# Zero matmuls on TensorE while the constants load, and a new order of head and middle work in the scan layer

A Trainium2 kernel in raw Bass, reviewed for correctness before it was run.

## The reference

~~~python
import numpy as np
import jax
import jax.numpy as jnp
def _softmax(x, axis=-1):
    return jax.nn.softmax(x, axis=axis)
def _gelu(x):
    return jax.nn.gelu(x, approximate=True)
def _silu(x):
    return jax.nn.silu(x)
def _sigmoid(x):
    return jax.nn.sigmoid(x)
def _layernorm(x, axis=-1, eps=1e-05):
    m = jnp.mean(x, axis=axis, keepdims=True)
    v = jnp.var(x, axis=axis, keepdims=True)
    return (x - m) / jnp.sqrt(v + eps)
def _scatter_add(tgt, idx, src, axis=0):
    return tgt.at[idx].add(src)
def _segment_sum(src, seg, n):
    return jax.ops.segment_sum(src, seg, n)
kernel_name = 'mk_macaron_d2_jaxref_r8_dedac5'
def setup_inputs(seed: int=0):
    np.random.seed(seed)
    _w = jnp.asarray
    def _L0_attn_setup():
        import jax, jax.numpy as jnp
        import numpy as np
        B, S, D = (2, 256, 128)
        NH, KVH = (16, 4)
        HD = D // NH
        ROPE_BASE = 10000.0
        def rotate_half(x):
            half = x.shape[-1] // 2
            x1, x2 = (x[..., :half], x[..., half:])
            return jnp.concatenate((-x2, x1), axis=-1)
        def rope_cache(seq_len, head_dim, base, dtype):
            half = head_dim // 2
            inv_freq = 1.0 / base ** (jnp.arange(half, dtype=jnp.float32) / max(1, half))
            t = jnp.arange(seq_len, dtype=jnp.float32)
            freqs = jnp.einsum('i,j->ij', t, inv_freq)
            emb = jnp.concatenate((freqs, freqs), axis=-1)
            cos = jnp.cos(emb)[None, None].astype(dtype)
            sin = jnp.sin(emb)[None, None].astype(dtype)
            return (sin, cos)
        key = jax.random.key(seed)
        ks = jax.random.split(key, 5)
        s = 0.02
        return {'x': jax.random.normal(ks[0], (B, S, D), dtype=jnp.float32), 'Wq': jax.random.normal(ks[1], (D, D), dtype=jnp.float32) * s, 'Wk': jax.random.normal(ks[2], (D, KVH * HD), dtype=jnp.float32) * s, 'Wv': jax.random.normal(ks[3], (D, KVH * HD), dtype=jnp.float32) * s, 'Wo': jax.random.normal(ks[4], (D, D), dtype=jnp.float32) * s}
    _L0_attn_in = _L0_attn_setup()
    def _L0_ffn_setup():
        import jax, jax.numpy as jnp
        import numpy as np
        D_MODEL = 128
        M = 64
        INNER = 16
        key = jax.random.key(seed)
        ks = jax.random.split(key, 9)
        def init(k, shape, fan_in):
            bound = 1.0 / np.sqrt(fan_in)
            return jax.random.uniform(k, shape, jnp.float32, -bound, bound)
        x = jax.random.normal(ks[0], (16, 512, D_MODEL), dtype=jnp.float32)
        Win = init(ks[1], (D_MODEL, M), D_MODEL)
        bin_ = init(ks[2], (M,), D_MODEL)
        W1 = init(ks[3], (M, INNER), 1)
        b1 = init(ks[4], (M, INNER), 1)
        W2 = init(ks[5], (M, INNER), INNER)
        b2 = init(ks[6], (M,), INNER)
        Wout = init(ks[7], (M, D_MODEL), M)
        bout = init(ks[8], (D_MODEL,), M)
        return {'x': x, 'Win': Win, 'bin_': bin_, 'W1': W1, 'b1': b1, 'W2': W2, 'b2': b2, 'Wout': Wout, 'bout': bout}
    _L0_ffn_in = _L0_ffn_setup()
    def _L1_attn_setup():
        import jax, jax.numpy as jnp
        import numpy as np
        B, T, D, P, ALPHA, PR = (4, 512, 128, 64, 4, 64)
        key = jax.random.key(seed)
        ks = jax.random.split(key, 9)
        g = lambda k, shape, scale: jax.random.normal(k, shape, jnp.float32) * scale
        return {'x': jax.random.normal(ks[0], (B, T, D), jnp.float32), 'W_toP': g(ks[1], (D, P), D ** (-0.5)), 'W_U': g(ks[2], (D, P, ALPHA), D ** (-0.5)), 'W_F': g(ks[3], (D, P), D ** (-0.5)), 'W_V': g(ks[4], (P, ALPHA), 1.0), 'W_lam': g(ks[5], (P, PR), P ** (-0.5)), 'B_mat': g(ks[6], (P, PR), P ** (-0.5)), 'C_mat': g(ks[7], (PR, P), PR ** (-0.5)), 'W_fromP': g(ks[8], (P, D), P ** (-0.5))}
    _L1_attn_in = _L1_attn_setup()
    def _L1_ffn_setup():
        import jax, jax.numpy as jnp
        import numpy as np
        NUM_EXPERTS = 8
        EXPERT_CAPACITY = 2.0
        DIM = 128
        HIDDEN_DIM = 512
        key = jax.random.key(seed)
        k_x, k_g, k_w1, k_w2 = jax.random.split(key, 4)
        n, t, d, f, e = (8, 128, DIM, HIDDEN_DIM, NUM_EXPERTS)
        x = jax.random.normal(k_x, (n, t, d), dtype=jnp.float32)
        gate_w = jax.random.normal(k_g, (e, d), dtype=jnp.float32) * 0.02
        w1 = jax.random.normal(k_w1, (e, d, f), dtype=jnp.float32) * 0.02
        w2 = jax.random.normal(k_w2, (e, f, d), dtype=jnp.float32) * 0.02
        return {'x': x, 'gate_w': gate_w, 'w1': w1, 'w2': w2}
    _L1_ffn_in = _L1_ffn_setup()
    _d = {'L0_attn_x': _L0_attn_in['x'], 'L0_attn_Wq': _L0_attn_in['Wq'], 'L0_attn_Wk': _L0_attn_in['Wk'], 'L0_attn_Wv': _L0_attn_in['Wv'], 'L0_attn_Wo': _L0_attn_in['Wo'], 'L0_ffn_Win': _L0_ffn_in['Win'], 'L0_ffn_bin_': _L0_ffn_in['bin_'], 'L0_ffn_W1': _L0_ffn_in['W1'], 'L0_ffn_b1': _L0_ffn_in['b1'], 'L0_ffn_W2': _L0_ffn_in['W2'], 'L0_ffn_b2': _L0_ffn_in['b2'], 'L0_ffn_Wout': _L0_ffn_in['Wout'], 'L0_ffn_bout': _L0_ffn_in['bout'], 'L1_attn_W_toP': _L1_attn_in['W_toP'], 'L1_attn_W_U': _L1_attn_in['W_U'], 'L1_attn_W_F': _L1_attn_in['W_F'], 'L1_attn_W_V': _L1_attn_in['W_V'], 'L1_attn_W_lam': _L1_attn_in['W_lam'], 'L1_attn_B_mat': _L1_attn_in['B_mat'], 'L1_attn_C_mat': _L1_attn_in['C_mat'], 'L1_attn_W_fromP': _L1_attn_in['W_fromP'], 'L1_ffn_gate_w': _L1_ffn_in['gate_w'], 'L1_ffn_w1': _L1_ffn_in['w1'], 'L1_ffn_w2': _L1_ffn_in['w2']}
    _x0 = _d['L0_attn_x']
    _d['L0_attn_x'] = jax.random.normal(jax.random.fold_in(jax.random.key(seed), 1), (16, 512, 128), dtype=_x0.dtype)
    del _x0
    return _d
def reference(L0_attn_x, L0_attn_Wq, L0_attn_Wk, L0_attn_Wv, L0_attn_Wo, L0_ffn_Win, L0_ffn_bin_, L0_ffn_W1, L0_ffn_b1, L0_ffn_W2, L0_ffn_b2, L0_ffn_Wout, L0_ffn_bout, L1_attn_W_toP, L1_attn_W_U, L1_attn_W_F, L1_attn_W_V, L1_attn_W_lam, L1_attn_B_mat, L1_attn_C_mat, L1_attn_W_fromP, L1_ffn_gate_w, L1_ffn_w1, L1_ffn_w2):
    def _L0_attn_ref(x, Wq, Wk, Wv, Wo):
        import jax, jax.numpy as jnp
        import numpy as np
        B, S, D = (2, 256, 128)
        NH, KVH = (16, 4)
        HD = D // NH
        ROPE_BASE = 10000.0
        def rotate_half(x):
            half = x.shape[-1] // 2
            x1, x2 = (x[..., :half], x[..., half:])
            return jnp.concatenate((-x2, x1), axis=-1)
        def rope_cache(seq_len, head_dim, base, dtype):
            half = head_dim // 2
            inv_freq = 1.0 / base ** (jnp.arange(half, dtype=jnp.float32) / max(1, half))
            t = jnp.arange(seq_len, dtype=jnp.float32)
            freqs = jnp.einsum('i,j->ij', t, inv_freq)
            emb = jnp.concatenate((freqs, freqs), axis=-1)
            cos = jnp.cos(emb)[None, None].astype(dtype)
            sin = jnp.sin(emb)[None, None].astype(dtype)
            return (sin, cos)
        bsz, seq_len, _ = x.shape
        scale = HD ** (-0.5)
        q = (x @ Wq).reshape(bsz, seq_len, NH, HD).transpose(0, 2, 1, 3)
        k = (x @ Wk).reshape(bsz, seq_len, KVH, HD).transpose(0, 2, 1, 3)
        v = (x @ Wv).reshape(bsz, seq_len, KVH, HD).transpose(0, 2, 1, 3)
        sin, cos = rope_cache(seq_len, HD, ROPE_BASE, q.dtype)
        q = q * cos + rotate_half(q) * sin
        k = k * cos + rotate_half(k) * sin
        rep = NH // KVH
        k = jnp.repeat(k, rep, axis=1)
        v = jnp.repeat(v, rep, axis=1)
        att = jnp.einsum('bhqd,bhkd->bhqk', q, k) * scale
        causal = jnp.tril(jnp.ones((seq_len, seq_len), dtype=bool))
        att = jnp.where(causal, att, jnp.finfo(att.dtype).min)
        att = jax.nn.softmax(att, axis=-1)
        y = jnp.einsum('bhqk,bhkd->bhqd', att, v)
        y = y.transpose(0, 2, 1, 3).reshape(bsz, seq_len, NH * HD)
        return y @ Wo
    def _L0_ffn_ref(x, Win, bin_, W1, b1, W2, b2, Wout, bout):
        import jax, jax.numpy as jnp
        import numpy as np
        D_MODEL = 128
        M = 64
        INNER = 16
        s = jnp.einsum('btd,dm->btm', x, Win) + bin_
        h = jax.nn.relu(s[..., None] * W1 + b1)
        g = jnp.einsum('btmh,mh->btm', h, W2) + b2
        out = jnp.einsum('btm,md->btd', g, Wout) + bout
        return out
    def _L1_attn_ref(x, W_toP, W_U, W_F, W_V, W_lam, B_mat, C_mat, W_fromP):
        import jax, jax.numpy as jnp
        import numpy as np
        B, T, D, P, ALPHA, PR = (4, 512, 128, 64, 4, 64)
        pre = jnp.einsum('btd,dp->btp', x, W_toP)
        U = jnp.einsum('btd,dpa->btpa', x, W_U)
        Fg = jax.nn.sigmoid(jnp.einsum('btd,dp->btp', x, W_F))
        Y = U * W_V
        t = Y.sum(-1) + pre
        lam = jax.nn.sigmoid(jnp.einsum('btp,pr->btr', Fg, W_lam))
        u_in = jnp.einsum('btp,pr->btr', t, B_mat)
        def step(s, inp):
            l, u = inp
            s = l * s + u
            return (s, s)
        s0 = jnp.zeros((x.shape[0], PR), x.dtype)
        _, s_seq = jax.lax.scan(step, s0, (lam.transpose(1, 0, 2), u_in.transpose(1, 0, 2)))
        s_seq = s_seq.transpose(1, 0, 2)
        t_tilde = t + jnp.einsum('btr,rp->btp', s_seq, C_mat)
        h = jnp.einsum('btp,pd->btd', t_tilde, W_fromP)
        return h
    def _L1_ffn_ref(x, gate_w, w1, w2):
        import jax, jax.numpy as jnp
        import numpy as np
        NUM_EXPERTS = 8
        EXPERT_CAPACITY = 2.0
        DIM = 128
        HIDDEN_DIM = 512
        n, t, d = x.shape
        e = gate_w.shape[0]
        k = int(EXPERT_CAPACITY * t / e)
        scores = jnp.einsum('ntd,ed->nte', x, gate_w)
        probs = jax.nn.softmax(scores, axis=-1)
        g, m = jax.lax.top_k(probs.transpose(0, 2, 1), k)
        batch_idx = jnp.arange(n)[:, None, None]
        xin = x[batch_idx, m]
        h = jnp.einsum('nekd,edf->nekf', xin, w1)
        h = jax.nn.gelu(h, approximate=False)
        h = jnp.einsum('nekf,efd->nekd', h, w2)
        out_tok = g[..., None] * h
        out = jnp.zeros((n, t, d), dtype=x.dtype).at[batch_idx, m].add(out_tok)
        return out
    x = L0_attn_x
    x = x + 0.5 * _L0_ffn_ref(_layernorm(x, axis=-1), L0_ffn_Win, L0_ffn_bin_, L0_ffn_W1, L0_ffn_b1, L0_ffn_W2, L0_ffn_b2, L0_ffn_Wout, L0_ffn_bout)
    x = x + _L0_attn_ref(_layernorm(x, axis=-1), L0_attn_Wq, L0_attn_Wk, L0_attn_Wv, L0_attn_Wo)
    x = x + 0.5 * _L0_ffn_ref(_layernorm(x, axis=-1), L0_ffn_Win, L0_ffn_bin_, L0_ffn_W1, L0_ffn_b1, L0_ffn_W2, L0_ffn_b2, L0_ffn_Wout, L0_ffn_bout)
    x = x + 0.5 * _L1_ffn_ref(_layernorm(x, axis=-1), L1_ffn_gate_w, L1_ffn_w1, L1_ffn_w2)
    x = x + _L1_attn_ref(_layernorm(x, axis=-1), L1_attn_W_toP, L1_attn_W_U, L1_attn_W_F, L1_attn_W_V, L1_attn_W_lam, L1_attn_B_mat, L1_attn_C_mat, L1_attn_W_fromP)
    x = x + 0.5 * _L1_ffn_ref(_layernorm(x, axis=-1), L1_ffn_gate_w, L1_ffn_w1, L1_ffn_w2)
    return x
_drawn_inputs = setup_inputs
def setup_inputs(seed=0):
    import zlib
    import numpy as np
    out = dict(_drawn_inputs(seed))
    spreads = {}
    factors = {'L0_attn_Wq': 8.0,
     'L0_attn_Wk': 8.0,
     'L0_attn_Wv': 5.475,
     'L0_attn_Wo': 5.554,
     'L0_ffn_bin_': 6.747,
     'L1_ffn_gate_w': 8.0,
     'L1_ffn_w1': 8.0,
     'L1_ffn_w2': 8.0}
    for name, (base, spread) in spreads.items():
        noise = np.random.default_rng([zlib.crc32(name.encode()), seed]).standard_normal(out[name].shape)
        drawn = base * np.exp(spread * noise) if base else spread * noise
        out[name] = jnp.asarray(drawn.astype(out[name].dtype))
    for name, factor in factors.items():
        out[name] = (out[name] * factor).astype(out[name].dtype)
    return out
~~~

## The kernel before

This version passed the check below.

Parts that the change does not touch are left out, as marked.

~~~python
from contextlib import ExitStack
import concourse.bass as bass
from concourse import mybir
F32 = mybir.dt.float32
BF16 = mybir.dt.bfloat16
U32 = mybir.dt.uint32
F32R = mybir.dt.float32r
ALU = mybir.AluOpType
ACT = mybir.ActivationFunctionType
AX = mybir.AxisListType
P = 128
NB = 16
T = 512
D = 128
C = T // P
EPS = 1e-5
NH, NKV = 16, 4
HD = D // NH
GH = NH // NKV
SCALE = HD ** -0.5
PARTS = 3
KQ = PARTS * PARTS * HD
KM = KQ + 2
MASKED = -1.0e38
M = 64
INNER = 16
HT = M * INNER // P
HV = {"qkv": 5, "gate": 4}
E = 8
F = 512
FC = F // P
K = 2 * T // E
PR = 64
W = 2
TURNS = NB // W
PACK = [("ident", P), ("win2", P), ("bin2", 1), ("w1p", HT), ("b1p", HT), ("w2p", HT), ("b2p", 1), ("wout2", D), ("pairsum", P),
        ("mhalf", W * C), ("wu", M * 4), ("wtop", M), ("maskf", P), ("gw", E), ("rowbase", 1),
        ("wq", D), ("wqs", D), ("wk", NKV * HD), ("wks", NKV * HD), ("wv", NKV * HD), ("wo", D)]
PACK_LATE = [("cosq", T), ("sinq", T), ("iota", T)]
def load_constants(nc, w, sb, sem, xres, x_in):
    h = {}
    for n, s, d in [
        ("nb1p", [P, HT], F32), ("w2d", [P, HT, M], F32), ("woutz", [P, W, D], F32), ("gbias", [P, len(HV)], F32),
        ("yrow", [P, D], F32), ("cosk", [W * NKV * HD, T], F32), ("sink", [W * NKV * HD, T], F32),
        ("identb", [P, P], BF16), ("maskb", [P, P], BF16),
        ("wtf", [P, P], F32), ("wlam", [P, PR], F32), ("bmat", [PR, PR], F32), ("wcw", [P, D], F32),
    ]:
        h[n] = sb(n, s, d)
    packs = []
    for name, columns in (("pack", PACK), ("pack_late", PACK_LATE)):
        pack, first = sb(name, [P, sum(c for _, c in columns)], F32), 0
        for n, c in columns:
            h[n] = pack[:, first:first + c]
            first += c
        packs.append((pack[:], w[name]))
    with ExitStack() as tmp:
        t = lambda n, s, d: tmp.enter_context(nc.sbuf_tensor(n, s, d))
        wout2, w2p, b2p, pairsum, wu, wtop = (h[n] for n in ("wout2", "w2p", "b2p", "pairsum", "wu", "wtop"))
        b1w2 = t("b1w2", [P, HT], F32)
        csum = t("csum", [P, len(HV)], F32)
        wv4 = t("wv4", [P, M * 4], F32)
        ct = t("ct", [PR, PR], F32)
        cps = tmp.enter_context(nc.psum_tensor("cps", [P, 512], F32))
        small_in = sem("small_in")
        fold, fold_mm, cast = sem("fold"), sem("fold_mm"), sem("cast")
        loads = [
            packs[0], (h["yrow"][:], w["bout"].to_broadcast([P, D])), (wv4[:], w["wv4"].to_broadcast([P, M * 4])),
            (h["wtf"][:, M:P], w["wf"]), (h["wlam"][PR:P, :], w["wlam"]), (h["bmat"][:], w["bmat"]),
            (ct[:], w["ct"]), (h["wcw"][0:PR, :], w["wfromp"]), packs[1], (h["cosk"][:], w["cosk"]), (h["sink"][:], w["sink"]),
        ]
        with nc.Block() as block:
            @block.sync
            def _(sp):
                def load_x(i):
                    sp.dma_start(xres[:, i * W:(i + 1) * W, :].rearrange("p n (c d) -> p n c d", c=C),
                                 w["x"][i * W:(i + 1) * W].rearrange("n (c p) d -> p n c d", p=P)).then_inc(x_in[i], 16)
                load_x(0)
                for dst, src in loads:
                    sp.dma_start(dst, src).then_inc(small_in, 16)
                for i in range(1, TURNS):
                    load_x(i)
                sp.wait_ge(small_in, 16 * len(loads))
            @block.vector
            def _(dve):
                v = nc.vector
                dve.wait_ge(small_in, 16 * len(loads))
                v.tensor_copy(h["identb"][:], h["ident"][:])
                v.tensor_copy(h["maskb"][:], h["maskf"][:])
                v.tensor_scalar(h["nb1p"][:], h["b1p"][:], -1.0, None, ALU.mult)
                for j in range(HT):
                    v.tensor_scalar(h["w2d"][:, j, :], pairsum[:, 0:M], w2p[:, j:j + 1], 0.5, ALU.mult, ALU.mult)
                v.memset(h["woutz"][:], 0.0).then_inc(cast, 1)
                dve.wait_ge(cast, 1)
                for b in range(W):
                    half = slice(b * M, (b + 1) * M)
                    v.tensor_copy(h["woutz"][half, b, :], wout2[half, :])
                v.tensor_scalar(h["yrow"][:], h["yrow"][:], 0.5, None, ALU.mult)
                v.tensor_tensor(b1w2[:], w2p[:], h["b1p"][:], ALU.mult).then_inc(fold, 1)
                dve.wait_ge(fold, 1)
                for x, made in enumerate(HV.values()):
                    part = v.tensor_reduce(csum[:, x:x + 1], b1w2[:, 0:made], AX.X, ALU.add)
                part.then_inc(fold, 1)
                dve.wait_ge(fold, 2)
                v.tensor_tensor(csum[:], csum[:], b2p[:].to_broadcast([P, len(HV)]), ALU.add).then_inc(fold, 1)
                v.tensor_tensor(wu[:], wu[:], wv4[:], ALU.mult).then_inc(fold, 1)
                dve.wait_ge(fold, 4)
                v.tensor_reduce(h["wtf"][:, 0:M], wu[:].rearrange("p (m a) -> p m a", a=4), AX.X, ALU.add).then_inc(fold, 1)
                dve.wait_ge(fold, 5)
                v.tensor_tensor(h["wtf"][:, 0:M], h["wtf"][:, 0:M], wtop[:], ALU.add)
                dve.wait_ge(fold_mm, 2)
                v.tensor_scalar(h["gbias"][:], cps[:, 0:len(HV)], 0.5, None, ALU.mult)
                v.tensor_copy(h["wcw"][PR:P, :], cps[PR:P, 128:256]).then_inc(cast, 1)
                dve.wait_ge(cast, 2)
            @block.tensor
            def _(pe):
                pe.wait_ge(small_in, 16 * len(loads))
                pe.wait_ge(fold, 3)
                pe.matmul(cps[:, 0:len(HV)], pairsum[:], csum[:], start=True, stop=True).then_inc(fold_mm, 1)
                pe.matmul(cps[PR:P, 128:256], ct[:], h["wcw"][0:PR, :], start=True, stop=True).then_inc(fold_mm, 1)
    return h
class Norm:
    def __init__(self, nc, name, sb, sem, h, xres):
        self.nc, self.h, self.xres = nc, h, xres
        self.stats = sb(name + "_stats", [P, W * C, 6], F32)
        self.mv = sb(name + "_mv", [P, W * C, 2], F32)
        self.vare = sb(name + "_vare", [P, W * C], F32)
        self.less = sb(name + "_less", [P, W * C], F32)
        self.rstd = sb(name + "_rstd", [P, W * C], F32)
        self.shift = sb(name + "_shift", [P, W * C], F32)
        self.xhat = [sb(f"{name}_xhat{b}", [P, T], F32) for b in range(W)]
        self.stats_done, self.mv_done = sem(name + "_stats_done"), sem(name + "_mv_done")
        self.var_done, self.rstd_done, self.shift_done = sem(name + "_var_done"), sem(name + "_rstd_done"), sem(name + "_shift_done")
        self.xhat_done = sem(name + "_xhat_done")
        self.dve_turn, self.pool_turn = sem(name + "_dve_turn"), sem(name + "_pool_turn")
    def statistics(self, dve, i):
        dve.sem_inc(self.dve_turn, 1)
        for b in range(W):
            for c in range(C):
                s = self.nc.vector.bn_stats(self.stats[:, b * C + c, :], self.xres[:, i * W + b, c * D:(c + 1) * D])
        s.then_inc(self.stats_done, 1)
    def aggregate(self, dve, i):
        after(dve, self.xhat_done, i * W)
        dve.wait_ge(self.stats_done, i + 1)
        dve.sem_inc(self.dve_turn, 1)
# ... lines 145 to 152 left out
    def root(self, pool, i):
        pool.wait_ge(self.var_done, i + 1)
        pool.sem_inc(self.pool_turn, 1)
        self.nc.gpsimd.tensor_tensor(self.rstd[:], self.vare[:], self.h["mhalf"][:], ALU.pow).then_inc(self.rstd_done, 1)
    def root_and_shift(self, pool, i):
        self.root(pool, i)
        pool.wait_ge(self.rstd_done, i + 1)
        pool.sem_inc(self.pool_turn, 1)
        self.nc.gpsimd.tensor_tensor(self.shift[:], self.less[:], self.rstd[:], ALU.mult).then_inc(self.shift_done, 1)
    def apply_dve(self, dve, i, xhat_used):
        dve.wait_ge(self.rstd_done, i + 1)
        after(dve, xhat_used, i * W)
        dve.sem_inc(self.dve_turn, 1)
        for b in range(W):
            for c in range(C):
                j = b * C + c
                s = self.nc.vector.tensor_scalar(
                    self.xhat[b][:, c * D:(c + 1) * D], self.xres[:, i * W + b, c * D:(c + 1) * D],
                    self.mv[:, j, 0:1], self.rstd[:, j:j + 1], ALU.subtract, ALU.mult)
            s.then_inc(self.xhat_done, 1)
    def apply(self, act, i):
        act.wait_ge(self.shift_done, i + 1)
        for b in range(W):
            for c in range(C):
                j = b * C + c
                s = self.nc.scalar.activation(
                    self.xhat[b][:, c * D:(c + 1) * D], self.xres[:, i * W + b, c * D:(c + 1) * D],
                    ACT.Identity, bias=self.shift[:, j:j + 1], scale=self.rstd[:, j:j + 1])
            s.then_inc(self.xhat_done, 1)
def moments(dve, norm, i):
    norm.statistics(dve, i)
    norm.aggregate(dve, i)
    norm.widen(dve, i)
class Gate:
    def __init__(self, nc, sb, sem, h, probs, bank):
# ... lines 188 to 194 left out
        self.probs_done = sem("probs_done")
    def tensor(self, pe, i, b, xhat_t):
        if b == 0:
            after(pe, self.read, i)
        for c in range(C):
            at = (b * C + c) * E
            mm = pe.matmul(self.bank[:, at:at + E], xhat_t[:, c * P:(c + 1) * P], self.h["gw"][:], start=True, stop=True)
        mm.then_inc(self.scored, 1)
    def keep(self, dve, i):
# ... lines 204 to 209 left out
    def softmax(self, dve):
# ... lines 211 to 221 left out
        dve.wait_ge(self.probs_done, 1)
def transpose_chunks(pe, out, src, ident):
    for c in range(C):
        last = pe.transpose(out[:, c * P:(c + 1) * P], src[:, c * P:(c + 1) * P], ident[:])
    return last
def after(eng, sem, value):
    if not (isinstance(value, int) and value <= 0):
        eng.wait_ge(sem, value)
def is_first(n):
    return isinstance(n, int) and n == 0
def pipeline(eng, turn):
# ... lines 233 to 245 left out
def mlp_layer(nc, sem, h, xres, tail_kind, name, x_in=None, q_dram=None, k_dram=None, v_all=None,
# ... lines 247 to 250 left out
    with ExitStack() as tmp:
        t = lambda n, s, d: tmp.enter_context(nc.sbuf_tensor(f"{name}_{n}", s, d))
        s = lambda n: sem(f"{name}_{n}")
        bank = lambda n: tmp.enter_context(nc.psum_tensor(f"{name}_{n}_ps", [P, T], F32))
# ... lines 255 to 271 left out
        if qkv:
            KR = NKV * HD
            TILES = [(f"q{b}", P) for b in range(W)] + [("k", W * KR)]
            NT = len(TILES)
            OUT = [16] * W + [16 * W * PARTS]
# ... lines 277 to 285 left out
            EARLY, LATE = range(NT), range(NT, NT + 2)
# ... lines 287 to 289 left out
        with nc.Block() as block:
            @block.sync
            def _(sp):
# ... lines 293 to 296 left out
                with sp.Fori(0, TURNS) as i:
# ... lines 298 to 307 left out
                    else:
                        for b in range(W):
                            sp.wait_ge(norm2.xhat_done, i * W + b + 1)
                            sp.dma_start(xn_dram[bass.ds((i * W + b) * T, T), :].rearrange("(c p) d -> p c d", p=P),
                                         norm2.xhat[b][:].rearrange("p (c d) -> p c d", c=C)).then_inc(xn_out[b], 16)
                if qkv:
                    for x in range(NT):
# ... lines 315 to 319 left out
            def _(pe):
# ... lines 321 to 340 left out
                def queries(i, b):
                    for j, wt in enumerate(("wq", "wqs")):
                        if b == 1 and j == 0:
                            after(pe, v_read, i)
                        if b == 0 and j == 0:
                            after(pe, rope_read, i * 2 * NT)
                            pe.wait_ge(x_added, min((i + 2) * W, NB) if isinstance(i, int) else (i + 2) * W)
                        pe.matmul(r_ps[2 * b + j][:], h[wt][:], xhat2_t[b][:], start=True, stop=True).then_inc(rope_full, 1)
                def keys(i):
                    for j, wt in enumerate(("wk", "wks")):
# ... lines 351 to 361 left out
                def turn_second(tail):
                    for b in range(W):
                        pe.wait_ge(norm2.xhat_done, tail * W + b + 1)
                        transpose_chunks(pe, xt2_ps[b], norm2.xhat[b], h["ident"]).then_inc(xt2_full, 1)
                def turn_first(head):
                    for b in range(W):
                        pe.wait_ge(norm1.xhat_done, head * W + b + 1)
                        transpose_chunks(pe, xt_ps[b], norm1.xhat[b], h["ident"]).then_inc(xt_full, 1)
                def project_in(head):
                    for b in range(W):
                        pe.wait_ge(xt_read, head * W + b + 1)
                        pe.matmul(s_ps[b][:], h["win2"][:], xhat_t[b][:], start=True, stop=True).then_inc(s_full, 1)
                def score(tail):
                    pe.wait_ge(xt2_read, tail * W + W)
                    for b in range(W):
                        gate.tensor(pe, tail, b, xhat2_t[b])
                def turn_qkv(ahead, head, middle, tail):
# ... lines 379 to 388 left out
                    if tail is not None:
                        pe.wait_ge(xt2_read, tail * W + W)
                        queries(tail, 0)
                    if head is not None:
# ... lines 393 to 416 left out
            def _(act):
                a = nc.scalar
                def split(tail, steps):
                    for x in steps:
                        if x < NT:
                            r = rot[TILES[x][0]]
                            act.wait_ge(full_done, tail * NT + x + 1)
                            a.activation(r["parts"][:, 0, :], r["a"][:], ACT.Copy).then_inc(p1_done, 1)
                        if 1 <= x <= NT:
                            r = rot[TILES[x - 1][0]]
                            act.wait_ge(r1_done, tail * NT + x)
                            a.activation(r["parts"][:, 1, :], r["b"][:], ACT.Copy).then_inc(p2_done, 1)
                def turn(ahead, head, middle, tail):
                    if middle is not None:
# ... lines 431 to 436 left out
                    if head is not None:
                        for b in range(W):
                            act.wait_ge(xt_full, head * W + b + 1)
                            a.activation(xhat_t[b][:], xt_ps[b][:], ACT.Copy).then_inc(xt_read, 1)
                    if qkv and tail is not None and not is_first(tail):
                        split(tail - 1, LATE)
# ... lines 443 to 462 left out
                def copy_second(tail):
                    for b in range(W):
                        act.wait_ge(xt2_full, tail * W + b + 1)
                        a.activation(xhat2_t[b][:], xt2_ps[b][:], ACT.Copy).then_inc(xt2_read, 1)
                pipeline(act, turn)
                if qkv:
# ... lines 469 to 473 left out
            def _(pool):
# ... lines 475 to 494 left out
                def turn(ahead, head, middle, tail):
                    if head is not None:
                        pool.wait_ge(norm1.xhat_done, (head + 1) * W)
                        pool.sem_inc(bias_turn, 1)
                        for b in range(W):
# ... lines 500 to 517 left out
            def _(dve):
# ... lines 519 to 526 left out
                def rope(i, x):
                    n, rows = TILES[x]
                    after(dve, parts_out[x], i * OUT[x])
                    for j, (dst, tab) in enumerate((("a", "cos"), ("b", "sin"))):
                        dve.wait_ge(rope_full, (i * NT + x) * 2 + j + 1)
                        v.tensor_tensor(rot[n][dst][:], r_ps[(2 * x + j) % 4][0:rows, :], h[tab + n[0]][:], ALU.mult).then_inc(rope_read, 1)
                def turn(ahead, head, middle, tail):
                    if ahead is not None:
# ... lines 535 to 563 left out
LA = 3
X_TILES = [[(0, j, 0)] for j in range(GH)] + [[(1, j, 0), (3, j, 384)] for j in range(GH)] + \
          [[(2, 2 * i, 0), (2, 2 * i + 1, 256)] for i in range(GH // 2)]
NX = len(X_TILES)
S_TILES = [(3, (0, 1), 512), (3, (2, 3), 512), (2, (0, 1), 512), (2, (2, 3), 512), (1, (0, 1, 2, 3), 256), (0, (0, 1, 2, 3), 128)]
NS = len(S_TILES)
S_BEFORE = {0: 0, 2: 1, 3: 2, 5: 3, 7: 4, 8: 5}
NG = NKV // 2
DEN = 2 * HD
WEIGH_AT, ROWS_AT, MISC_AT = 2, 3, 7
def attention(nc, sem, h, xres, q_dram, k_dram, v_all):
    m_dram = nc.dram_tensor("row_max", [2, 2, NH * C, P], BF16, kind="Internal").ap()
    with ExitStack() as tmp:
        t = lambda n, s, d: tmp.enter_context(nc.sbuf_tensor(f"at_{n}", s, d))
        ps = lambda n, s, d: tmp.enter_context(nc.psum_tensor(f"at_{n}_ps", s, d))
# ... lines 579 to 617 left out
        FIRST, LAST = (0, 0, 0), (NB - 1, 1, NB // 2 - 1)
        def use(n, g, rows):
            if is_first(n):
                return LA - 1 + g + (0 if rows else 1)
# ... lines 622 to 624 left out
        with nc.Block() as block:
# ... lines 626 to 658 left out
            def _(pe):
# ... lines 660 to 691 left out
                def max_rows(n, u, r, g, at):
                    pe.wait_ge(s_read, (n * NKV + g + 1) * NS)
                    after(pe, misc_read, at)
                    pe.transpose(misc[0:GH * C, 0:P], negmax[u][:, g * GH:(g + 1) * GH, :].rearrange("p j c -> p (j c)"),
                                 h["ident"][:]).then_inc(misc_full, 1)
                def turn_output(n, p, at):
                    pe.wait_ge(o_copied, n * NG + p + 1)
                    pe.wait_ge(misc_read, at)
                    transpose_chunks(pe, misc, o_t[p], h["ident"]).then_inc(misc_full, 1)
                def turn_normal(at):
                    pe.wait_ge(misc_read, at)
# ... lines 703 to 747 left out
            def _(act):
                a = nc.scalar
                def copy_rows(n, g, at):
                    act.wait_ge(misc_full, at + 1)
                    after(act, m2_done, n * NKV + g - 1)
                    a.activation(m_row[g % 2][:], misc[0:GH * C, 0:P], ACT.Copy).then_inc(misc_read, 1)
                def copy_output(n, p):
                    act.wait_ge(pv_done, n * NKV + (p + 1) * 2)
                    a.activation(o_t[p][:], o_ps[:], ACT.Copy).then_inc(o_copied, 1)
                def copy_normal(at):
                    act.wait_ge(misc_full, at + 1)
                    a.activation(o_nt[:], misc[:], ACT.Copy).then_inc(misc_read, 1)
                def step(n, u, r):
                    for g in range(NKV):
# ... lines 762 to 831 left out
            def _(dve):
                v = nc.vector
                def maxima(n, u, r, g, k):
# ... lines 835 to 837 left out
                    v.tensor_reduce(negmax[u][:, h0:h0 + len(heads), c],
                                    s_ps[k % 2][:, 0:len(heads) * pitch].rearrange("p (j w) -> p j w", w=pitch)[:, :, 0:w],
                                    AX.X, ALU.max, negate=True).then_inc(s_read, 1)
                def normalise(n, p, at):
                    dve.wait_ge(misc_full, at + 1)
# ... lines 843 to 877 left out
def split_weights(nc, block, sb, sem, h, weights):
# ... lines 879 to 888 left out
    def _(act):
        for x, hi, lo, w, into in tiles:
            act.wait_ge(into, 16)
            nc.scalar.activation(hi, x, ACT.Copy).then_inc(hi_done, 1)
    @block.gpsimd
    def _(pool):
        for n, (x, hi, lo, w, into) in enumerate(tiles):
            pool.wait_ge(hi_done, n + 1)
            nc.gpsimd.tensor_tensor(lo, x, hi.bitcast(F32), ALU.subtract).then_inc(lo_done, 1)
        pool.wait_ge(lo_done, len(tiles))
def choose_tokens(nc, sb, sem, h, probs, name, weights=None):
    local = sb(f"{name}_local", [K, NB * E], F32)
    rows = sb(f"{name}_rows", [K, NB * E], U32)
    weight = sb(f"{name}_weight", [K, NB * E], F32)
    with ExitStack() as tmp:
        t = lambda n, s, d: tmp.enter_context(nc.sbuf_tensor(f"{name}_{n}", s, d))
# ... lines 905 to 909 left out
        pps = tmp.enter_context(nc.psum_tensor(f"{name}_pps", [P, T], F32))
        tps = [tmp.enter_context(nc.psum_tensor(f"{name}_tps{j}", [P, P], F32)) for j in range(3)]
        turned, copied, top, indexed, removed, numbers, tables = (
            sem(f"{name}_{n}") for n in ("turned", "copied", "top", "indexed", "removed", "numbers", "tables"))
        with nc.Block() as block:
# ... lines 915 to 926 left out
            def _(dve):
# ... lines 928 to 944 left out
                v.tensor_copy(local[:], tps[0][:]).then_inc(tables, 1)
                v.tensor_copy(rows[:], tps[1][:]).then_inc(tables, 1)
                v.tensor_scalar(weight[:], tps[2][:], 0.5, None, ALU.mult).then_inc(tables, 1)
                dve.wait_ge(tables, 3)
    return local, rows, weight
def experts_layer(nc, sem, h, xres, xn_dram, probs, name, out, weights=None):
    U = 2
    S = E
    TU = NB // U
    HC = FC // 2
    N = U * K
    with ExitStack() as tmp:
        t = lambda n, s, d: tmp.enter_context(nc.sbuf_tensor(f"{name}_{n}", s, d))
        ps = lambda n, s: tmp.enter_context(nc.psum_tensor(f"{name}_{n}_ps", s, F32))
        s = lambda n: sem(f"{name}_{n}")
        two = lambda n, sh, d=F32R: [t(f"{n}{j}", sh, d) for j in range(2)]
        local, rows, weight = choose_tokens(nc, lambda n, sh, d: tmp.enter_context(nc.sbuf_tensor(n, sh, d)), sem, h, probs, name, weights)
# ... lines 962 to 1003 left out
        SUMS_AT = S + 3
        TURN_AT = [SUMS_AT + 2 + u for u in range(U)]
# ... lines 1006 to 1009 left out
        with nc.Block() as block:
            @block.gpsimd
            def _(pool):
                def gather(i):
                    for k in range(S):
                        after(pool, t_full, (i - 1) * S + k + 1)
                        pool.sem_inc(pool_turn, 1)
                        of_turn = rows[:, bass.ds(i * U * E, U * E)].rearrange("p (u e) -> p e u", u=U)
                        nc.gpsimd.tensor_copy(row_c[k][:], of_turn[:, k]).then_inc(rows_done, 1)
                        pool.wait_ge(rows_done, i * S + k + 1)
                        pool.sem_inc(pool_turn, 1)
# ... lines 1021 to 1028 left out
            def _(pe):
# ... lines 1030 to 1045 left out
                def down(i, k, q):
                    after(pe, yt_read, q)
                    pairs = [(h["w2_hi"], hid_hi), (h["w2_hi"], hid_lo), (h["w2_lo"], hid_hi)]
                    for f in range(FC):
                        if f % HC == 0:
                            pe.wait_ge(hl_done, q * 2 + f // HC + 1)
                        for j, (w2, x) in enumerate(pairs):
                            mm = pe.matmul(yt_ps[:], w2[:, k, f * D:(f + 1) * D], x[k % 2][:, f, :], start=(f == 0 and j == 0),
                                           stop=(f == FC - 1 and j == len(pairs) - 1))
                    mm.then_inc(yt_full, 1)
                def transpose_back(i, k, q):
                    pe.wait_ge(yt_read, q + 1)
                    after(pe, yl_done, q)
                    for u in range(U):
                        mm = pe.transpose(y_ps[:, u, :], y_t[k % 2][:, u * K:(u + 1) * K], h["ident"][:])
                    mm.then_inc(y_full, 1)
                def give_back(i, k, q):
# ... lines 1063 to 1066 left out
                    for u in range(U):
                        pe.matmul(acc[u][:], y_hi[k % 2][:, u, :], hot[k % 2][:, u, :], start=(k == 0), stop=False, skip_group_check=True)
                        mm = pe.matmul(acc[u][:], y_lo[k % 2][:, u, :], hot[k % 2][:, u, :], start=False, stop=(k == S - 1),
                                       skip_group_check=True)
                    mm.then_inc(returned, 1)
                def slot(i, k):
                    run(i, k, (0, transpose), (1, up), (2, down), (3, transpose_back), (4, give_back))
                    for u in range(U):
                        turn = turn_at(i, k, TURN_AT[u])
                        if turn is not None:
                            pe.wait_ge(acc_read, turn * U + u + 1)
                            after(pe, x_added, turn * U + u)
                            transpose_chunks(pe, o_ps, acc_sb[u], h["ident"]).then_inc(o_full, 1)
                slots(pe, slot)
            @block.scalar
            def _(act):
                a = nc.scalar
                def split_x(i, k, q):
                    act.wait_ge(t_full, q + 1)
                    a.activation(x_hi[k % 2][:], t_ps[:], ACT.Copy).then_inc(xh_done, 1)
                def gelu(i, k, q):
                    for half in range(2):
# ... lines 1089 to 1092 left out
                def copy_y(i, k, q):
                    act.wait_ge(yt_full, q + 1)
                    a.activation(y_t[k % 2][:], yt_ps[:], ACT.Copy).then_inc(yt_read, 1)
                def weigh(i, k, q):
                    act.wait_ge(y_full, q + 1)
                    act.wait_ge(cols_done, q * 2 + 2)
                    for u in range(U):
                        y = a.activation(y_hi[k % 2][:, u, :], y_ps[:, u, :], ACT.Copy, scale=wgt_c[k % 2][:, u:u + 1])
                    y.then_inc(yh_done, 1)
                def slot(i, k):
                    run(i, k, (0, split_x), (1, gelu), (2, copy_y), (3, weigh))
                    turn = turn_at(i, k, SUMS_AT)
                    if turn is not None:
                        act.wait_ge(returned, turn * S + S)
                        for u in range(U):
                            a.activation(acc_sb[u][:], acc[u][:], ACT.Copy).then_inc(acc_read, 1)
                slots(act, slot)
            @block.vector
            def _(dve):
# ... lines 1112 to 1115 left out
                def split_hid(i, k, q):
                    for half in range(2):
                        chunks = slice(half * HC, (half + 1) * HC)
                        dve.wait_ge(gelu_done, q * 2 + half + 1)
                        v.tensor_tensor(hid_lo[k % 2][:, chunks, :], hid[half][:], whole(hid_hi[k % 2][:, chunks, :]),
# ... lines 1121 to 1152 left out
def scan_layer(nc, sem, h, xres, xn_dram, probs):
    with ExitStack() as tmp:
        t = lambda n, s, d: tmp.enter_context(nc.sbuf_tensor(f"sc_{n}", s, d))
        s = lambda n: sem(f"sc_{n}")
        bank = lambda n: tmp.enter_context(nc.psum_tensor(f"sc_{n}_ps", [P, T], F32))
        norm1, norm2 = Norm(nc, "n1", t, s, h, xres), Norm(nc, "n2", t, s, h, xres)
        xhat_t = [t(f"xhat_t{b}", [P, T], F32) for b in range(W)]
        xhat2_t = [t(f"xhat2_t{b}", [P, T], F32) for b in range(W)]
        ts = [[t(f"ts{u}{b}", [P, T], F32) for b in range(W)] for u in range(2)]
        fg = [t(f"fg{b}", [P, T], F32) for b in range(W)]
        lam = [t(f"lam{b}", [P, T], F32) for b in range(W)]
        xt_ps, tf_ps, y_ps = [[bank(f"{n}{b}") for b in range(W)] for n in ("xt", "tf", "y")]
        gate = Gate(nc, t, s, h, probs, bank("gate"))
        xt_full, xt_read, tf_full, tf_read, u_full, lam_full, lam_done = (
            s("xt_full"), s("xt_read"), s("tf_full"), s("tf_read"), s("u_full"), s("lam_full"), s("lam_done"))
        scanned, y_full, x_added, xt2_full, xt2_read, pe_turn = (
            s("scanned"), s("y_full"), s("x_added"), s("xt2_full"), s("xt2_read"), s("pe_turn"))
        xn_out = [s(f"xn_out{b}") for b in range(W)]
        lo = slice(PR, P)
        with nc.Block() as block:
            @block.sync
            def _(sp):
                with sp.Fori(0, TURNS) as i:
                    for b in range(W):
                        sp.wait_ge(norm2.xhat_done, i * W + b + 1)
                        sp.dma_start(xn_dram[bass.ds((i * W + b) * T, T), :].rearrange("(c p) d -> p c d", p=P),
                                     norm2.xhat[b][:].rearrange("p (c d) -> p c d", c=C)).then_inc(xn_out[b], 16)
                for b in range(W):
                    sp.wait_ge(xn_out[b], 16 * TURNS)
            @block.tensor
            def _(pe):
                def turn(ahead, head, middle, tail):
                    if middle is not None:
                        for b in range(W):
                            pe.wait_ge(tf_read, middle * W + b + 1)
                            after(pe, x_added, (middle - 1) * W + b + 1)
                            pe.sem_inc(pe_turn, 1)
                            pe.matmul(tf_ps[b][lo, :], h["wlam"][lo, :], fg[b][lo, :], start=True, stop=True).then_inc(lam_full, 1)
                            pe.matmul(y_ps[b][lo, :], h["bmat"][:], ts[middle % 2][b][0:PR, :], start=True, stop=True).then_inc(u_full, 1)
                    if head is not None:
                        for b in range(W):
                            pe.wait_ge(norm1.xhat_done, head * W + b + 1)
                            if tail is not None and not is_first(tail):
                                pe.wait_ge(xt2_read, tail * W - W + b + 1)
                            transpose_chunks(pe, xt_ps[b], norm1.xhat[b], h["ident"]).then_inc(xt_full, 1)
                    if head is not None:
                        for b in range(W):
                            pe.wait_ge(xt_read, head * W + b + 1)
                            if middle is not None:
                                pe.wait_ge(lam_done, middle * W + b + 1)
                            pe.matmul(tf_ps[b][:], h["wtf"][:], xhat_t[b][:], start=True, stop=True).then_inc(tf_full, 1)
                    if tail is not None and not is_first(tail):
                        score(tail - 1)
                    if middle is not None:
                        for b in range(W):
                            pe.wait_ge(scanned, middle * W + b + 1)
                            for c in range(C):
                                mm = pe.matmul(y_ps[b][:, c * P:(c + 1) * P], ts[middle % 2][b][:, c * P:(c + 1) * P], h["wcw"][:], start=True, stop=True)
                            mm.then_inc(y_full, 1)
                    if tail is not None:
                        for b in range(W):
                            pe.wait_ge(norm2.xhat_done, tail * W + b + 1)
                            transpose_chunks(pe, xt_ps[b], norm2.xhat[b], h["ident"]).then_inc(xt2_full, 1)
                def score(tail):
                    pe.wait_ge(xt2_read, tail * W + W)
                    for b in range(W):
                        gate.tensor(pe, tail, b, xhat2_t[b])
                unrolled(turn)
                score(TURNS - 1)
            @block.scalar
            def _(act):
                a = nc.scalar
                def turn(ahead, head, middle, tail):
                    if middle is not None:
                        for b in range(W):
                            act.wait_ge(lam_full, middle * W + b + 1)
                            a.activation(lam[b][lo, :], tf_ps[b][lo, :], ACT.Sigmoid).then_inc(lam_done, 1)
                    if head is not None:
                        for b in range(W):
                            act.wait_ge(xt_full, head * W + b + 1)
                            a.activation(xhat_t[b][:], xt_ps[b][:], ACT.Copy).then_inc(xt_read, 1)
                    if tail is not None:
                        for b in range(W):
                            after(act, xn_out[b], tail * 16)
                        norm2.apply(act, tail)
                    if head is not None:
                        for b in range(W):
                            act.wait_ge(tf_full, head * W + b + 1)
                            a.activation(ts[head % 2][b][0:PR, :], tf_ps[b][0:PR, :], ACT.Copy)
                            a.activation(fg[b][lo, :], tf_ps[b][lo, :], ACT.Sigmoid).then_inc(tf_read, 1)
                    if tail is not None:
                        for b in range(W):
                            act.wait_ge(xt2_full, tail * W + b + 1)
                            a.activation(xhat2_t[b][:], xt_ps[b][:], ACT.Copy).then_inc(xt2_read, 1)
                unrolled(turn)
                gate.scalar(act)
            @block.gpsimd
            def _(pool):
                def turn(ahead, head, middle, tail):
                    if tail is not None:
                        norm2.root_and_shift(pool, tail)
                    if ahead is not None:
                        norm1.root(pool, ahead)
                unrolled(turn)
            @block.vector
            def _(dve):
                v = nc.vector
                def turn(ahead, head, middle, tail):
# ... lines 1261 to 1265 left out
                    if ahead is not None:
                        moments(dve, norm1, ahead)
                    if tail is not None and not is_first(tail):
                        gate.keep(dve, tail - 1)
                    if middle is not None:
# ... lines 1271 to 1275 left out
                    if ahead is not None:
                        norm1.apply_dve(dve, ahead, xt_full)
                unrolled(turn)
                gate.keep(dve, TURNS - 1)
                gate.softmax(dve)
def program(nc, w, out):
    with ExitStack() as ctx:
        sb = lambda n, s, d: ctx.enter_context(nc.sbuf_tensor(n, s, d))
        sem = lambda n: ctx.enter_context(nc.semaphore(n))
        dram = lambda n, s, d: nc.dram_tensor(n, s, d, kind="Internal").ap()
# ... lines 1286 to 1293 left out
        def layer(build, *args, **kw):
            sems = []
            def sem(n):
                sems.append(nc.alloc_semaphore(name=n))
# ... lines 1298 to 1309 left out
_OUTS = [((16, 512, 128), 'float32')]
def layouts(i):
# ... lines 1312 to 1340 left out
    w["cosk"], w["sink"] = (np.tile(np.repeat(x, NKV, 0), (W, 1)) for x in (cos, sin))
    at = np.arange(P)
    w["ident"] = np.eye(P, dtype=f32)
    w["pairsum"] = np.tile(np.eye(M, dtype=f32), (2, 2))
    w["mask"] = np.where(at[None, :] > at[:, None], f32(MASKED), f32(0))
# ... lines 1346 to 1352 left out
def kernel(**inputs):
# ... lines 1354 to 1359 left out
    for name, a in layouts(inputs).items():
        arrays[f"in_{name}_dram"] = a
        w[name] = nc.dram_tensor(f"in_{name}_dram", a.shape, _mybir.dt.from_np(a.dtype), kind="ExternalInput").ap()
    outs = [nc.dram_tensor(f"out_{i}_dram", s, _mybir.dt.from_np(_np.dtype(d)), kind="ExternalOutput").ap()
# ... lines 1364 to 1368 left out
~~~

## The change

While the constants are still being loaded, TensorE runs a series of bf16 matmuls on a zeroed tile into four otherwise unused PSUM banks. They cover three widths and three row layouts, so the array is already active when the real work starts. In the scan layer, TensorE now transposes the head pair and ScalarE copies it out before either engine turns to the middle pair's gate and input products. The head no longer queues behind the wait for the earlier residual add, and no arithmetic changes.

~~~diff
--- before.py
+++ after.py
@@ -60,8 +60,11 @@
         csum = t("csum", [P, len(HV)], F32)
         wv4 = t("wv4", [P, M * 4], F32)
         ct = t("ct", [PR, PR], F32)
         cps = tmp.enter_context(nc.psum_tensor("cps", [P, 512], F32))
+        zero = t("zero", [P, T], BF16)
+        idle_ps = [tmp.enter_context(nc.psum_tensor(f"idle{j}", [P, T], F32)) for j in range(4)]
+        zeroed = sem("zeroed")
         small_in = sem("small_in")
         fold, fold_mm, cast = sem("fold"), sem("fold_mm"), sem("cast")
         loads = [
             packs[0], (h["yrow"][:], w["bout"].to_broadcast([P, D])), (wv4[:], w["wv4"].to_broadcast([P, M * 4])),
@@ -79,8 +82,11 @@
                     sp.dma_start(dst, src).then_inc(small_in, 16)
                 for i in range(1, TURNS):
                     load_x(i)
                 sp.wait_ge(small_in, 16 * len(loads))
+            @block.gpsimd
+            def _(pool):
+                nc.gpsimd.memset(zero[:], 0.0).then_inc(zeroed, 1)
             @block.vector
             def _(dve):
                 v = nc.vector
                 dve.wait_ge(small_in, 16 * len(loads))
@@ -112,8 +118,14 @@
                 v.tensor_copy(h["wcw"][PR:P, :], cps[PR:P, 128:256]).then_inc(cast, 1)
                 dve.wait_ge(cast, 2)
             @block.tensor
             def _(pe):
+                pe.wait_ge(zeroed, 1)
+                for n in (T, P, M):
+                    for rows in ([slice(0, P)], [slice(0, 50)], [slice(0, 50), slice(M, M + 50)]):
+                        for k in range(8):
+                            at = rows[k % len(rows)]
+                            pe.matmul(idle_ps[k % 4][:, 0:n], zero[at, 0:P], zero[at, 0:n], start=True, stop=True)
                 pe.wait_ge(small_in, 16 * len(loads))
                 pe.wait_ge(fold, 3)
                 pe.matmul(cps[:, 0:len(HV)], pairsum[:], csum[:], start=True, stop=True).then_inc(fold_mm, 1)
                 pe.matmul(cps[PR:P, 128:256], ct[:], h["wcw"][0:PR, :], start=True, stop=True).then_inc(fold_mm, 1)
@@ -1181,21 +1193,21 @@
                     sp.wait_ge(xn_out[b], 16 * TURNS)
             @block.tensor
             def _(pe):
                 def turn(ahead, head, middle, tail):
+                    if head is not None:
+                        for b in range(W):
+                            pe.wait_ge(norm1.xhat_done, head * W + b + 1)
+                            if tail is not None and not is_first(tail):
+                                pe.wait_ge(xt2_read, tail * W - W + b + 1)
+                            transpose_chunks(pe, xt_ps[b], norm1.xhat[b], h["ident"]).then_inc(xt_full, 1)
                     if middle is not None:
                         for b in range(W):
                             pe.wait_ge(tf_read, middle * W + b + 1)
                             after(pe, x_added, (middle - 1) * W + b + 1)
                             pe.sem_inc(pe_turn, 1)
                             pe.matmul(tf_ps[b][lo, :], h["wlam"][lo, :], fg[b][lo, :], start=True, stop=True).then_inc(lam_full, 1)
                             pe.matmul(y_ps[b][lo, :], h["bmat"][:], ts[middle % 2][b][0:PR, :], start=True, stop=True).then_inc(u_full, 1)
-                    if head is not None:
-                        for b in range(W):
-                            pe.wait_ge(norm1.xhat_done, head * W + b + 1)
-                            if tail is not None and not is_first(tail):
-                                pe.wait_ge(xt2_read, tail * W - W + b + 1)
-                            transpose_chunks(pe, xt_ps[b], norm1.xhat[b], h["ident"]).then_inc(xt_full, 1)
                     if head is not None:
                         for b in range(W):
                             pe.wait_ge(xt_read, head * W + b + 1)
                             if middle is not None:
@@ -1222,16 +1234,16 @@
             @block.scalar
             def _(act):
                 a = nc.scalar
                 def turn(ahead, head, middle, tail):
+                    if head is not None:
+                        for b in range(W):
+                            act.wait_ge(xt_full, head * W + b + 1)
+                            a.activation(xhat_t[b][:], xt_ps[b][:], ACT.Copy).then_inc(xt_read, 1)
                     if middle is not None:
                         for b in range(W):
                             act.wait_ge(lam_full, middle * W + b + 1)
                             a.activation(lam[b][lo, :], tf_ps[b][lo, :], ACT.Sigmoid).then_inc(lam_done, 1)
-                    if head is not None:
-                        for b in range(W):
-                            act.wait_ge(xt_full, head * W + b + 1)
-                            a.activation(xhat_t[b][:], xt_ps[b][:], ACT.Copy).then_inc(xt_read, 1)
                     if tail is not None:
                         for b in range(W):
                             after(act, xn_out[b], tail * 16)
                         norm2.apply(act, tail)
~~~

## The check

The check is the build for the chip, then a run in the instruction-level simulator with its race detector on. The run must end, and the outputs must be finite and agree with the reference within bounds. The ways it can end:

A. it passes
B. a data race: two accesses to the same memory (SBUF, PSUM or DRAM) that nothing orders, a PSUM bank conflict among them
C. a semaphore race: a wait that different increments can meet, or an increment or clear that is not ordered with a wait and can change what the wait sees
D. deadlock or hang: instructions wait on each other for ever, whether the build finds the cycle, the simulator stops, or the run times out
E. NaN or inf turns up in an output or on the way
F. wrong values: finite, but they differ from the reference by more than the check allows
G. a read of memory that was never written or still holds another tile's data, or an access out of bounds
H. the build refuses the kernel: no space, an operand or instruction that the hardware rules do not allow, or a check of the builder such as low-precision accumulation
I. the chip stops the program with an error

## The review, before the run

**Zero matmuls, operands.** GpSimd writes all of `zero` with `memset(zero[:], 0.0).then_inc(zeroed, 1)`, and TensorE starts with `pe.wait_ge(zeroed, 1)`. There is one increment and one wait, so nothing unwritten is read. Row slices 0:50 and 64:114 start at legal row positions. Both operands are bf16, the output is fp32, and the widest output is 512 columns, which is one bank.

**Space.** PSUM holds `cps` plus four `idle` banks, five of eight. `zero` costs 1 KiB per partition and is temporary. One semaphore is added.

**Lifetime.** The zero matmuls signal nothing themselves. They precede the two `fold_mm` matmuls on TensorE, and DVE waits for `fold_mm` 2 before its part of the block ends. The kernel already relies on in-order TensorE completion: `transpose_chunks` signals only its last transpose. Reuse of `zero` and the banks by the next layer is therefore ordered. Nothing reads the idle banks, and every group has `start=True, stop=True`.

**Row tiles and banks (least trusted place).** The Trainium skill's PSUM page says different row tiles must not write one bank at the same time.
- In the alternating case, even k uses rows 0:50 with banks 0 and 2, and odd k uses rows 64:114 with banks 1 and 3. No bank is shared.
- At the step from the second layout to the third, bank 1 goes from the lower tile (k=5) to the upper tile (k=1). Three lower-tile matmuls lie between them: k=6, k=7 and the new k=0. That new k=0 must follow k=7 on the same rows.
- Bank 3 changes tile with the same distance.
- The full-row layout separates one width from the next.

A detector that treats row tiles as independent streams could object here. In-order matmuls make it safe.

**Scan layer, TensorE.** Take turn k.
- The head transposes wait for `norm1.xhat_done` of the head, which DVE gives at the end of turn k-1. They also wait for `xt2_read` up to `tail * W - W + b + 1`, which ScalarE gives at the end of turn k-1. Neither depends on this turn's `lam` matmul, so moving them first closes no cycle.
- For tail 0 or None, `xt_ps` was last read by the previous head's copy. The previous projection already waited for that through `xt_read`.

**Scan layer, ScalarE.** The copy needs only `xt_full`, and `lam` needs only `lam_full`; TensorE now produces them in that order. The projection then waits for both `xt_read` and `lam_done`, and ScalarE produces both before `norm2.apply`. The DVE wait `apply_dve(dve, ahead, xt_full)` is met earlier than before.

**Orderings that the old order might have supplied.**
- `xhat_t`: overwritten after `xt_full`, which follows the previous projection on TensorE.
- `fg` and `ts[head % 2]`: written after `tf_full`. That projection still follows the `lam` and `u` matmuls in program order, and the wait on `x_added` of middle-1.
- `lam`: rewritten after `lam_full`. TensorE issues that only after `x_added` for the same b, so the earlier scan is finished.
- `tf_ps`: the `lam` write waits for `tf_read`, and the next projection waits for `lam_done`.
- `y_ps`: the `u` write waits for `x_added`, and the output product waits for `scanned`.
- `norm1.xhat`: DVE overwrites it only after `xt_full` reaches `ahead * W`.
- `norm2.xhat` and `xhat2_t`: the code and order around them are unchanged.

**Counts.** Each moved block keeps its increments, W per turn for `xt_full`, `xt_read`, `lam_full`, `u_full` and `lam_done`. No wait value changed. `x_added` for middle 0 gives -1 and 0, which `after` skips.

**Numerics.** The same operands feed the same instructions. The zero products reach no output.

A 0.88, B 0.05, C 0.01, D 0.02, E 0.005, F 0.005, G 0.01, H 0.015, I 0.005.

Forecast: A

## The result

The version failed with a data race.

~~~text
PsumBankConflict: PSUM bank conflict (core 0): PE WRITE(idle1) and the earlier PE WRITE(idle1) both use PSUM bank 2, partitions 0-31, and nothing orders them: the earlier instruction is PE instruction #14 and engine PE is only synchronized with PE instructions through #0. PSUM collision: two Tensor Engine matmuls from different row tiles (stationary operands at SBUF partitions 0 and 64, tiling mode 64x128) write the same PSUM bank quadrant (partitions 0-127 and 0-127) without ordering. The PE array runs different row tiles of one tiling mode concurrently; on trn2 this is NRT error 1004 (PSUM_COLLISION) at 4 or more fp32 columns per matmul and silently wrong sums at 1-2 columns. Order the two with a semaphore wait, or put them on different banks. (neuron-cc's scheduler fences such pairs, in a pass concourse does not run; Tile serializes the accesses to each PSUM bank.)
Prior Instruction I-125 :  PE Matmult out=[dt.float32@idle1_set:[[512, 128], [1, 512]]] in=[dt.bfloat16@zero_set:[[512, 50], [1, 512]], dt.bfloat16@zero_set:[[512, 50], [1, 128]]] start_tensor_calc=True stop_tensor_calc=True tile_size=(64, 128) tile_position=(0, 0) 
Current Instruction I-129 :  PE Matmult out=[dt.float32@idle1_set:[[512, 128], [1, 512]]] in=[dt.bfloat16@zero_set+32768:[[512, 50], [1, 512]], dt.bfloat16@zero_set+32768:[[512, 50], [1, 128]]] start_tensor_calc=True stop_tensor_calc=True tile_size=(64, 128) tile_position=(64, 0) 
  Fi
~~~

## The repair

A later version passed the same check. Against the failing version:

~~~diff
--- before.py
+++ after.py
@@ -118,19 +118,19 @@
                 v.tensor_copy(h["wcw"][PR:P, :], cps[PR:P, 128:256]).then_inc(cast, 1)
                 dve.wait_ge(cast, 2)
             @block.tensor
             def _(pe):
                 pe.wait_ge(zeroed, 1)
                 for n in (T, P, M):
                     for rows in ([slice(0, P)], [slice(0, 50)], [slice(0, 50), slice(M, M + 50)]):
                         for k in range(8):
                             at = rows[k % len(rows)]
-                            pe.matmul(idle_ps[k % 4][:, 0:n], zero[at, 0:P], zero[at, 0:n], start=True, stop=True)
+                            pe.matmul(idle_ps[k % len(rows) * 2 + k // 2 % 2][:, 0:n], zero[at, 0:P], zero[at, 0:n], start=True, stop=True)
                 pe.wait_ge(small_in, 16 * len(loads))
                 pe.wait_ge(fold, 3)
                 pe.matmul(cps[:, 0:len(HV)], pairsum[:], csum[:], start=True, stop=True).then_inc(fold_mm, 1)
                 pe.matmul(cps[PR:P, 128:256], ct[:], h["wcw"][0:PR, :], start=True, stop=True).then_inc(fold_mm, 1)
     return h
 class Norm:
     def __init__(self, nc, name, sb, sem, h, xres):
         self.nc, self.h, self.xres = nc, h, xres
         self.stats = sb(name + "_stats", [P, W * C, 6], F32)
~~~

## Why

The fault is in the new zero-matmul loop: the bank choice `idle_ps[k % 4]` ignores the row slice `at = rows[k % len(rows)]`.

At each width, the second layout `[slice(0, 50)]` runs on rows starting at partition 0 for every k, so it writes all four banks. The third layout alternates `slice(0, 50)` and `slice(M, M + 50)`. Its odd k start at partition 64 and, by `k % 4`, write banks `idle1` and `idle3`. Fifty rows become a 64-row tile, as `tile_size=(64, 128)` shows. The stationary operand `zero[at, 0:P]` has 128 columns, so every matmul covers all 128 output partitions, and quadrants do not separate the two tiles.

The tool's pair can be counted out. Both outputs are 512 columns wide, so this is the pass `n = T`.
- Layout one holds eight matmuls, numbered #1 to #8.
- Layout two is then #9 to #16, and its k=5 is #14, the number in the message. It writes `idle1` from `tile_position=(0, 0)`.
- Four matmuls on (I-125 to I-129) comes layout three, k=1, which writes `idle1` from `tile_position=(64, 0)`.
- `idle1` is reported as bank 2, after `cps` and `idle0`.

No zero matmul carries a `then_inc`, and TensorE waits for none of them. The tool therefore says that TensorE is synchronized only "through #0". It reports two row tiles of mode 64x128 writing one bank quadrant without ordering. Program order on TensorE does not count for this pair.

The arithmetic gives the same pattern for `idle3`, k=7 against k=3, and again at widths 128 and 64. The printed message stops at the first pair.

The repair changes only the bank index, to `k % len(rows) * 2 + k // 2 % 2`.
- With one row slice, the first term is 0, so k runs through banks 0, 0, 1, 1, 0, 0, 1, 1.
- With two slices, even k (rows 0:50) get banks 0, 1, 0, 1 and odd k (rows 64:114) get 2, 3, 2, 3.

At every width, the tile at partition 64 now has `idle2` and `idle3` to itself. The tile at partition 0 and the full-row layout stay in `idle0` and `idle1`. No bank is shared by two row tiles of the 64-row mode, so no ordering between them is needed. This is a cure, not a silenced check: it is the remedy the message offers, "put them on different banks". The two tiles can still run side by side in layout three.

The reordered head and middle blocks in the scan layer have nothing to do with the fault. The repair leaves them as they are, and the repaired version passed the same check. The `zeroed` semaphore, the memset and the space taken are also unchanged.

The evidence does not settle whether the checker would also have objected to an upper-tile write in one width against a lower-tile write in the next, with full-row matmuls between. It does not show whether a semaphore wait between layouts two and three would have passed either (not run).

## On a chip

The hazard is real on trn2: the Trainium skill's "PSUM — Partial Sum Buffer" reports error 1004 when two row tiles of one mode write one bank quadrant at four or more columns, and every width here is at least 64. Nothing shown settles whether this pair, with three matmuls of the lower tile between its members, would overlap in time, since the skill's "TensorE: Matmul & The Clock Gate" has matmuls start and complete in program order. The harm would be the error status rather than wrong values, because no code shown reads the idle banks.

## The review in hindsight

The review found the exact pair, "bank 1 goes from the lower tile (k=5) to the upper tile (k=1)", named bank 3 as well, and called this the least trusted place. It even wrote that "A detector that treats row tiles as independent streams could object here". It then closed the point with "In-order matmuls make it safe", gave B 0.05 and forecast A.

That step took program order for ordering. The rule it had just cited forbids two row tiles in one bank at the same time, and leaves the synchronisation to software. An in-order finish does not exclude an overlap: row tiles run concurrently by design. The check includes a race detector, so the question was what orders the two writes explicitly. The loop has no `then_inc` on any zero matmul and no wait inside it.

The Lifetime paragraph cited `transpose_chunks` for in-order completion before `zero` and the banks are reused, and the version that passed still relies on that; it does not carry over to this pair. Those transposes use all 128 rows, so no second row tile is involved.

A table of row start against bank for layouts two and three would have shown a shared bank with no semaphore. The rest held: the scan-layer reordering judged safe there is still in the version that passed.

## What to carry to other kernels

When matmuls use fewer rows than the array and start at different partitions, list each row tile with the PSUM banks it writes, across neighbouring loops as well as inside one. Two row tiles of one mode must not write one bank quadrant with nothing that orders them: separate banks cure this, and so does a semaphore wait or an explicit drain between them. For such a pair the race detector did not accept TensorE program order, and three matmuls in between did not help here. Warm-up work whose result nobody reads is held to the same rule.
